# Unfold, grouped 1x1 convolution, attention-like product and pooled max over images

A Trainium2 kernel in raw Bass, and a series of changes to it. Each change is traced through the code, then its result is given.

The kernel runs eight images through a software pipeline in which each call of `image(n, ...)` does the convolution and all but the last `y` transpose of image `n` while it finishes image `n - 1`, with six middle images in a `Fori` loop of two images per trip. TensorE does the matmuls and transposes into PSUM. ScalarE rounds most values to a high part, VectorE subtracts to get the low part and forms the box sums and outputs, GpSimd forms `t1` and `t2`, and the sync engine issues all loads and stores. Most buffers (`xn`, `t1`, `t2`, `box_hi`, `out_sb`, `xg_raw`) have two slots chosen by image, half or group parity. Hand-written semaphores order everything, with thresholds computed from the image number, such as 8 halves or 16 box steps per image.

## The reference

~~~python
import numpy as np
import jax
import jax.numpy as jnp
def _softmax(x, axis=-1):
    return jax.nn.softmax(x, axis=axis)
def _gelu(x):
    return jax.nn.gelu(x, approximate=True)
def _silu(x):
    return jax.nn.silu(x)
def _sigmoid(x):
    return jax.nn.sigmoid(x)
def _layernorm(x, axis=-1, eps=1e-5):
    m = jnp.mean(x, axis=axis, keepdims=True)
    v = jnp.var(x, axis=axis, keepdims=True)
    return (x - m) / jnp.sqrt(v + eps)
def _scatter_add(tgt, idx, src, axis=0):
    return tgt.at[idx].add(src)
def _segment_sum(src, seg, n):
    return jax.ops.segment_sum(src, seg, n)
kernel_name = 'mk_conv_seq_d1_conv_nchw128_aab832'
def setup_inputs(seed: int = 0):
    np.random.seed(seed)
    _w = jnp.asarray
    def _rec_inputs():
        import jax
        import jax.numpy as jnp
        _gk = jax.random.key(seed)
        x = -0.0002928 + 1 * jax.random.normal(jax.random.fold_in(_gk, 1), (8, 128, 64, 64), jnp.float32)
        return x
    x = _rec_inputs()
    def _L0_conv_setup():
        import math
        import jax, jax.numpy as jnp
        import numpy as np
        def _unfold(x, kh, kw, dh, dw, ph, pw):
            n, c, h, w = x.shape
            xp = jnp.pad(x, ((0, 0), (0, 0), (ph, ph), (pw, pw)))
            patches = jnp.stack([xp[:, :, i * dh:i * dh + h, j * dw:j * dw + w] for i in range(kh) for j in range(kw)], axis=2)
            return patches
        key = jax.random.key(seed)
        k1, k2, k3, k4 = jax.random.split(key, 4)
        n, c, h, w = (8, 128, 64, 64)
        x = jax.random.normal(k1, (n, c, h, w), dtype=jnp.float32)
        p1_w = 0.1 * jax.random.normal(k2, (1, c, h, 1), dtype=jnp.float32)
        p7_w = jax.random.normal(k3, (c, c), dtype=jnp.float32) / np.sqrt(c)
        p10_w = jax.random.normal(k4, (c * 21, c // 4), dtype=jnp.float32) / np.sqrt(c // 4)
        return {'x': x, 'p1_w': p1_w, 'p7_w': p7_w, 'p10_w': p10_w}
    _L0_conv_all = _L0_conv_setup()
    _L0_conv_in = {k: v for k, v in _L0_conv_all.items() if k in ('p1_w', 'p7_w', 'p10_w', )}
    del _L0_conv_all
    return {
        "x": x,
        "L0_conv_p1_w": _L0_conv_in["p1_w"],
        "L0_conv_p7_w": _L0_conv_in["p7_w"],
        "L0_conv_p10_w": _L0_conv_in["p10_w"],
    }
def reference(x, L0_conv_p1_w, L0_conv_p7_w, L0_conv_p10_w):
    import jax
    import jax.numpy as jnp
    def _L0_conv_ref(x, p1_w, p7_w, p10_w):
        import math
        import jax, jax.numpy as jnp
        import numpy as np
        def _unfold(x, kh, kw, dh, dw, ph, pw):
            n, c, h, w = x.shape
            xp = jnp.pad(x, ((0, 0), (0, 0), (ph, ph), (pw, pw)))
            patches = jnp.stack([xp[:, :, i * dh:i * dh + h, j * dw:j * dw + w] for i in range(kh) for j in range(kw)], axis=2)
            return patches
        n, c, h, w = x.shape
        g = 4
        t1 = p1_w * x
        t2 = x + t1
        t4 = jax.nn.relu(x)
        t5 = _unfold(x, 3, 7, 1, 1, 1, 3)
        t7 = jnp.einsum('oc,nchw->nohw', p7_w, t4)
        t8 = _unfold(t7, 1, 5, 1, 3, 0, 6)
        t9 = x[:, :, None] - t8
        xg = t2.reshape(n, g, c // g, h, w)
        wg = p10_w.reshape(g, c * 21 // g, c // g)
        t10 = jnp.einsum('ngihw,goi->ngohw', xg, wg).reshape(n, c * 21, h, w)
        t1f = t1.reshape(n, c, h * w)
        t5f = t5.reshape(n, c * 21, h * w)
        t11 = jnp.einsum('nck,nmk->ncm', t1f, t5f) / math.sqrt(h * w)
        t12 = t9.mean(2)
        t13 = jnp.einsum('ncm,nmk->nck', t11, t10.reshape(n, c * 21, h * w))
        t13 = t13.reshape(n, c, h, w) / math.sqrt(c * 21)
        return jnp.maximum(t13, t12)
    def _gn(v, G=32, eps=1e-5):
        B_, C_, H_, W_ = v.shape
        g = v.reshape(B_, G, C_ // G, H_, W_)
        m = jnp.mean(g, axis=(2, 3, 4), keepdims=True)
        s = jnp.var(g, axis=(2, 3, 4), keepdims=True)
        return ((g - m) / jnp.sqrt(s + eps)).reshape(v.shape)
    def _ln_c(v, eps=1e-6):
        m = jnp.mean(v, axis=1, keepdims=True)
        s = jnp.var(v, axis=1, keepdims=True)
        return (v - m) / jnp.sqrt(s + eps)
    def _ln_t(v, eps=1e-5):
        m = jnp.mean(v, axis=-1, keepdims=True)
        s = jnp.var(v, axis=-1, keepdims=True)
        return (v - m) / jnp.sqrt(s + eps)
    def _to_tokens(v):
        B_, C_, H_, W_ = v.shape
        return v.reshape(B_, C_, H_ * W_).transpose(0, 2, 1)
    def _from_tokens(t, like):
        B_, C_, H_, W_ = like.shape
        return t.transpose(0, 2, 1).reshape(B_, C_, H_, W_)
    x = _L0_conv_ref(x, L0_conv_p1_w, L0_conv_p7_w, L0_conv_p10_w)
    return x
_drawn_inputs = setup_inputs
def setup_inputs(seed=0):
    import zlib
    import numpy as np
    out = dict(_drawn_inputs(seed))
    spreads = {}
    factors = {}
    for name, (base, spread) in spreads.items():
        noise = np.random.default_rng([zlib.crc32(name.encode()), seed]).standard_normal(out[name].shape)
        drawn = base * np.exp(spread * noise) if base else spread * noise
        out[name] = jnp.asarray(drawn.astype(out[name].dtype))
    for name, factor in factors.items():
        out[name] = (out[name] * factor).astype(out[name].dtype)
    return out
~~~

## The kernel

This version passes the check below.

~~~python
from contextlib import ExitStack
import concourse.bass as bass
from concourse import mybir
P = 128
N_IMG, C, H, W = 8, 128, 64, 64
GROUPS = 4
CG = C // GROUPS
KH, KW = 3, 7
TAPS = KH * KW
PIX = H * W
HALF = 512
ROWS, COLS = 16, 32
UNITS = 8
FS = 4
BH, BW = 33, 35
XG = BH * BW
JH, JW = 2, 4
LO, RB_W = 3, 38
PS_W = 35
SCALE = 1.0 / ((H * W) ** 0.5 * (C * TAPS) ** 0.5)
FIFTH = -1.0 / 5.0
F32 = mybir.dt.float32
F32R = mybir.dt.float32r
ALU = mybir.AluOpType
ACT = mybir.ActivationFunctionType
EXTRAS = {
    0: [], 1: [],
    2: [("T", 0), ("F", 0), ("T", 1)],
    3: [("T", 2), ("F", 1), ("T", 3)],
    4: [("F", 2), ("T", 4), ("F", 3)],
    5: [("T", 5), ("F", 4), ("T", 6)],
    6: [("F", 5), ("T", 7), ("F", 6)],
    7: [("F", 7)],
}
def conv_seq_kernel(nc, x_nat, x_conv, p1, p7T, p10, ident_in, out):
    with ExitStack() as ctx:
        def sb(name, shape, dt=F32):
            return ctx.enter_context(nc.sbuf_tensor(name, shape, dt))
        def psum(name, shape):
            return ctx.enter_context(nc.psum_tensor(name, shape, F32))
        def sem(name):
            return ctx.enter_context(nc.semaphore(name))
        conv_w_hi = sb("conv_w_hi", [P, GROUPS, JH, JW, P], F32R)
        conv_w_lo = sb("conv_w_lo", [P, GROUPS, JH, JW, P], F32R)
        p7_raw = sb("p7_raw", [P, P])
        p7_hi = sb("p7_hi", [P, P], F32R)
        p7_lo = sb("p7_lo", [P, P], F32R)
        ident = sb("ident", [P, P])
        p1_sb = sb("p1_sb", [P, H])
        p1_plus = sb("p1_plus", [P, H])
        xg_raw = sb("xg_raw", [P, 2, XG])
        xg_hi = sb("xg_hi", [P, 2, XG], F32R)
        xg_lo = sb("xg_lo", [P, 2, XG], F32R)
        xn = sb("xn", [P, 2, FS, 2 * HALF])
        t1 = sb("t1", [P, 2, HALF])
        t1T = sb("t1T", [P, 2, 4, 4, 2, P], F32R)
        y_sb = sb("y_sb", [P, 2, HALF])
        yT_hi = sb("yT_hi", [P, 2, 4, 4, GROUPS * CG], F32R)
        yT_lo = sb("yT_lo", [P, 2, 4, 4, GROUPS * CG], F32R)
        a_cross = sb("a_cross", [P, P])
        aT = sb("aT", [P, P])
        aT_hi = sb("aT_hi", [P, P], F32R)
        aT_lo = sb("aT_lo", [P, P], F32R)
        relu_pad = sb("relu_pad", [P, 2, ROWS, RB_W])
        pair_sum = sb("pair_sum", [P, 2, ROWS, PS_W])
        box = sb("box", [P, 2, ROWS, COLS])
        box_hi = sb("box_hi", [P, 2, HALF], F32R)
        box_lo = sb("box_lo", [P, 2, HALF], F32R)
        t2 = sb("t2", [P, 2, HALF])
        t2_hi = sb("t2_hi", [P, 2, HALF], F32R)
        t2_lo = sb("t2_lo", [P, 2, HALF], F32R)
        out_sb = sb("out_sb", [P, 2, HALF])
        w_raw = xn[:, 1, :, :].rearrange("p f k -> p (f k)")[:, 0:GROUPS * TAPS * CG]
        w_hi = yT_hi[:].rearrange("p q t r m -> p (q t r m)")[:, 0:GROUPS * TAPS * CG]
        w_lo = yT_lo[:].rearrange("p q t r m -> p (q t r m)")[:, 0:GROUPS * TAPS * CG]
        ps_conv = psum("ps_conv", [P, 2, HALF])
        ps_y = psum("ps_y", [P, HALF])
        ps_t = psum("ps_t", [P, HALF])
        ps_p7 = psum("ps_p7", [P, 2, HALF])
        ps_t13 = psum("ps_t13", [P, 2, HALF])
        ps_a = ps_p7[:, 0, 0:2 * P]
        w_loaded = sem("w_loaded")
        small_loaded = sem("small_loaded")
        xg_loaded = [sem(f"xg_loaded{i}") for i in range(2)]
        xn_loaded = [[sem(f"xn_loaded{p}{f}") for f in range(FS)] for p in range(2)]
        w_zeroed = sem("w_zeroed")
        w_hi_ready = sem("w_hi_ready")
        w_lo_ready = sem("w_lo_ready")
        w_placed = sem("w_placed")
        p1_plus_ready = sem("p1_plus_ready")
        p7h_ready = sem("p7h_ready")
        p7l_ready = sem("p7l_ready")
        relu_zeroed = sem("relu_zeroed")
        xh_ready = sem("xh_ready")
        xl_ready = sem("xl_ready")
        conv_done = sem("conv_done")
        y_copied = sem("y_copied")
        ytr_done = sem("ytr_done")
        yth_ready = sem("yth_ready")
        ytl_ready = sem("ytl_ready")
        t1_ready = sem("t1_ready")
        ttr_done = sem("ttr_done")
        tth_ready = sem("tth_ready")
        ttl_ready = sem("ttl_ready")
        a_done = sem("a_done")
        a_cross_ready = sem("a_cross_ready")
        aT_steps = sem("aT_steps")
        relu_ready = sem("relu_ready")
        box_steps = sem("box_steps")
        boxh_ready = sem("boxh_ready")
        boxl_ready = sem("boxl_ready")
        t2_ready = sem("t2_ready")
        t2h_ready = sem("t2h_ready")
        t2l_ready = sem("t2l_ready")
        p7_done = sem("p7_done")
        t13_done = sem("t13_done")
        base_ready = sem("base_ready")
        out_ready = sem("out_ready")
        stored = [sem(f"stored{i}") for i in range(2)]
        AT_STEPS = 3
        BOX_STEPS = 4
        W_PLACE_ENGINES = 3
        def wait(eng, s, value):
            if not (isinstance(value, int) and value <= 0):
                eng.wait_ge(s, value)
        def images(eng, run):
            run(0, 0, 0, True, False)
            with eng.Fori(0, (N_IMG - 2) // 2) as i:
                run(2 * i + 1, i, 1, True, True)
                run(2 * i + 2, i + 1, 0, True, True)
            run(N_IMG - 1, (N_IMG - 1) // 2, 1, True, True)
            run(N_IMG, N_IMG // 2, 0, False, True)
        block = ctx.enter_context(nc.Block())
        @block.sync
        def _(sp):
            def load_group(n, kk, g):
                wait(sp, xh_ready, 4 * n + g - 1)
                wait(sp, xl_ready, 4 * n + g - 1)
                sp.dma_start(xg_raw[:, g % 2, :], x_conv[n, g, :, :]).then_inc(xg_loaded[g % 2], 16)
            def load_chunk(n, par, f, before):
                if before is not None:
                    sp.wait_ge(out_ready, 8 * before + 2 * f + 2)
                sp.dma_start(xn[:, par, f, :], x_nat[n, :, f, :]).then_inc(xn_loaded[par][f], 16)
            def store(n, h):
                wait(sp, out_ready, 8 * n + h + 1)
                sp.dma_start(out[n, :, h // 2, (h % 2) * HALF:(h % 2 + 1) * HALF],
                             out_sb[:, h % 2, :]).then_inc(stored[h % 2], 16)
            for s in stored:
                sp.sem_inc(s, 16)
            w_src = p10.rearrange("(g c t) i -> c g (t i)", g=GROUPS, t=TAPS)
            for b in range(4):
                sp.dma_start(w_raw[CG * b:CG * (b + 1), :].rearrange("p (g m) -> p g m", g=GROUPS),
                             w_src).then_inc(w_loaded, 16)
            load_group(0, 0, 0)
            sp.dma_start(p1_sb[:], p1).then_inc(small_loaded, 16)
            sp.dma_start(ident[:], ident_in).then_inc(small_loaded, 16)
            sp.dma_start(p7_raw[:], p7T).then_inc(small_loaded, 16)
            load_group(0, 0, 1)
            for f in range(FS):
                load_chunk(0, 0, f, None)
            def image(n, k, par, conv, fin):
                more = not isinstance(n, int) or n < N_IMG - 1
                if isinstance(n, int) and n == 0:
                    wait(sp, w_hi_ready, 1)
                    wait(sp, w_lo_ready, 1)
                if conv:
                    load_group(n, 0, 2)
                    load_group(n, 0, 3)
                if more:
                    load_group(n + 1, 0, 0)
                if fin:
                    store(n - 1, 0)
                if more:
                    load_group(n + 1, 0, 1)
                if fin:
                    store(n - 1, 1)
                for f in range(FS):
                    if more:
                        load_chunk(n + 1, 1 - par, f, n - 1 if fin else None)
                    if fin and f < FS - 1:
                        store(n - 1, 2 * f + 2)
                        store(n - 1, 2 * f + 3)
            images(sp, image)
            for s in stored:
                sp.wait_ge(s, 16 * 4 * N_IMG + 16)
        @block.gpsimd
        def _(pool):
            nc.gpsimd.memset(conv_w_hi[:].bitcast(F32), 0.0).then_inc(w_zeroed, 1)
            nc.gpsimd.memset(conv_w_lo[:].bitcast(F32), 0.0).then_inc(w_zeroed, 1)
            nc.gpsimd.memset(relu_pad[:], 0.0).then_inc(relu_zeroed, 1)
            def by_rows(src, f):
                return src[:, ROWS * f:ROWS * (f + 1)].unsqueeze(2).broadcast_to([P, ROWS, COLS])
            def half_of(par, h):
                return xn[:, par, h // 2, (h % 2) * HALF:(h % 2 + 1) * HALF].rearrange("p (a b) -> p a b", a=ROWS)
            def t1_half(n, k, par, h):
                wait(pool, ttr_done, 8 * n + h - 1)
                pool.wait_ge(xn_loaded[par][h // 2], 16 * k + 16)
                nc.gpsimd.tensor_tensor(t1[:, h % 2, :].rearrange("p (a b) -> p a b", a=ROWS),
                                        half_of(par, h), by_rows(p1_sb, h // 2), ALU.mult).then_inc(t1_ready, 1)
            def t2_half(m, par, h):
                if h >= 2:
                    pool.wait_ge(t2h_ready, 8 * m + h - 1)
                    pool.wait_ge(t2l_ready, 8 * m + h - 1)
                else:
                    pool.wait_ge(ytr_done, 8 * m + 8)
                nc.gpsimd.tensor_tensor(t2[:, h % 2, :].rearrange("p (a b) -> p a b", a=ROWS),
                                        half_of(par, h), by_rows(p1_plus, h // 2), ALU.mult).then_inc(t2_ready, 1)
            pool.wait_ge(small_loaded, 48)
            pool.wait_ge(p1_plus_ready, 1)
            def image(n, k, par, conv, fin):
                for kind, h in (("t2", 0), ("t2", 1), ("t1", 0), ("t1", 1), ("t1", 2), ("t2", 2), ("t1", 3),
                                ("t2", 3), ("t1", 4), ("t2", 4), ("t2", 5), ("t1", 5), ("t1", 6), ("t2", 6),
                                ("t1", 7), ("t2", 7)):
                    if kind == "t1" and conv:
                        t1_half(n, k, par, h)
                    if kind == "t2" and fin:
                        t2_half(n - 1, 1 - par, h)
            images(pool, image)
        @block.scalar
        def _(act):
            def copy(dst, src):
                return nc.scalar.activation(dst, src, ACT.Copy)
            def split_group(n, s, kk):
                act.wait_ge(xg_loaded[s], 16 * kk + 16)
                copy(xg_hi[:, s, :], xg_raw[:, s, :]).then_inc(xh_ready, 1)
            def relu(m, k, par, f):
                if f:
                    act.wait_ge(box_steps, BOX_STEPS * (4 * m + f))
                act.wait_ge(xn_loaded[par][f], 16 * k + 16)
                nc.scalar.activation(relu_pad[:, :, :, LO:LO + COLS],
                                     xn[:, par, f, :].rearrange("p (w a b) -> p w a b", w=2, a=ROWS),
                                     ACT.Relu).then_inc(relu_ready, 1)
            def prepare(m, h):
                if h >= 2:
                    act.wait_ge(t13_done, 8 * m + h - 1)
                act.wait_ge(box_steps, BOX_STEPS * (4 * m + h // 2 + 1))
                copy(box_hi[:, h % 2, :], box[:, h % 2, :, :].rearrange("p a b -> p (a b)")).then_inc(boxh_ready, 1)
                act.wait_ge(t2_ready, 8 * m + h + 1)
                copy(t2_hi[:, h % 2, :], t2[:, h % 2, :]).then_inc(t2h_ready, 1)
            def y_high(idx, u):
                wait(act, ytr_done, idx + 1)
                copy(yT_hi[:, u % 2, :, :, CG * (u // 2):CG * (u // 2 + 1)],
                     ps_y[:].rearrange("p (t r i) -> p t r i", t=4, r=4)).then_inc(yth_ready, 1)
            act.wait_ge(w_loaded, 64)
            copy(w_hi, w_raw).then_inc(w_hi_ready, 1)
            act.wait_ge(small_loaded, 48)
            copy(p7_hi[:], p7_raw[:]).then_inc(p7h_ready, 1)
            split_group(0, 0, 0)
            act.wait_ge(w_zeroed, 2)
            act.wait_ge(w_hi_ready, 1)
            place_blocks(nc, copy, conv_w_hi, w_hi, 0, w_placed)
            split_group(0, 1, 0)
            act.wait_ge(relu_zeroed, 1)
            def image(n, k, par, conv, fin):
                for u in range(UNITS):
                    if conv:
                        act.wait_ge(conv_done, 8 * n + u + 1)
                        wait(act, ytr_done, 8 * n + u - 1)
                        copy(y_sb[:, u % 2, :], ps_conv[:, u % 2, :]).then_inc(y_copied, 1)
                    if u == 0:
                        if fin:
                            y_high(8 * n - 1, UNITS - 1)
                            m, mk, mpar = n - 1, k - 1 + par, 1 - par
                            relu(m, mk, mpar, 0)
                            prepare(m, 0)
                            prepare(m, 1)
                            relu(m, mk, mpar, 1)
                    if u == 1 and fin:
                        act.wait_ge(a_done, n)
                        nc.scalar.activation(a_cross[:], ps_a[:, P:2 * P], ACT.Copy,
                                             scale=SCALE).then_inc(a_cross_ready, 1)
                    if u > 0 and conv:
                        y_high(8 * n + u - 1, u - 1)
                    for kind, h in EXTRAS[u]:
                        if kind == "T" and conv:
                            act.wait_ge(ttr_done, 8 * n + h + 1)
                            q, r = h // 2 % 2, h // 4 * 2 + h % 2
                            copy(t1T[:, q, :, r, 0, :],
                                 ps_t[:].rearrange("p (t c) -> p t c", t=4)).then_inc(tth_ready, 1)
                        if kind == "F" and fin and h + 2 < 8:
                            prepare(m, h + 2)
                    if u in (2, 4) and fin:
                        relu(m, mk, mpar, u // 2 + 1)
                    if u % 2 and conv:
                        g = u // 2 + 2
                        if g < GROUPS or not isinstance(n, int) or n < N_IMG - 1:
                            split_group(n, g % 2, 2 * n + g // 2)
            images(act, image)
        @block.vector
        def _(dve):
            def low(dst, exact, high):
                return nc.vector.tensor_tensor(dst, exact, high.bitcast(F32), ALU.subtract)
            def split_group(idx, s):
                dve.wait_ge(xh_ready, idx + 1)
                low(xg_lo[:, s, :], xg_raw[:, s, :], xg_hi[:, s, :]).then_inc(xl_ready, 1)
            def box_sums(m, f):
                base = BOX_STEPS * (4 * m + f)
                dve.wait_ge(relu_ready, 4 * m + f + 1)
                nc.vector.tensor_tensor(pair_sum[:, 0], relu_pad[:, 0, :, 0:PS_W],
                                        relu_pad[:, 1, :, 1:1 + PS_W], ALU.add).then_inc(box_steps, 1)
                nc.vector.tensor_tensor(pair_sum[:, 1], relu_pad[:, 1, :, 0:PS_W],
                                        relu_pad[:, 0, :, 2:2 + PS_W], ALU.add).then_inc(box_steps, 1)
                if f:
                    dve.wait_ge(boxh_ready, 8 * m + 2 * f)
                    dve.wait_ge(boxl_ready, 8 * m + 2 * f)
                dve.wait_ge(box_steps, base + 2)
                nc.vector.tensor_tensor(box[:], pair_sum[:, :, :, 0:COLS],
                                        pair_sum[:, :, :, LO:LO + COLS], ALU.add).then_inc(box_steps, 1)
                dve.wait_ge(box_steps, base + 3)
                nc.vector.tensor_tensor(box[:], box[:], relu_pad[:, :, :, 2 * LO:2 * LO + COLS],
                                        ALU.add).then_inc(box_steps, 1)
            def prepare(m, h):
                dve.wait_ge(boxh_ready, 8 * m + h + 1)
                low(box_lo[:, h % 2, :], box[:, h % 2, :, :].rearrange("p a b -> p (a b)"),
                    box_hi[:, h % 2, :]).then_inc(boxl_ready, 1)
                dve.wait_ge(t2h_ready, 8 * m + h + 1)
                low(t2_lo[:, h % 2, :], t2[:, h % 2, :], t2_hi[:, h % 2, :]).then_inc(t2l_ready, 1)
            def y_low(idx, u):
                dve.wait_ge(yth_ready, idx + 1)
                high = yT_hi[:, u % 2, :, :, CG * (u // 2):CG * (u // 2 + 1)]
                low(yT_lo[:, u % 2, :, :, CG * (u // 2):CG * (u // 2 + 1)],
                    ps_y[:].rearrange("p (t r i) -> p t r i", t=4, r=4), high).then_inc(ytl_ready, 1)
            def output_half(m, h, par):
                dve.wait_ge(p7_done, 8 * m + h + 1)
                dve.wait_ge(stored[h % 2], 16 * (4 * m + h // 2) + 16)
                nc.vector.scalar_tensor_tensor(
                    out=out_sb[:, h % 2, :], in0=ps_p7[:, h % 2, :], scalar=FIFTH,
                    in1=xn[:, par, h // 2, (h % 2) * HALF:(h % 2 + 1) * HALF],
                    op0=ALU.mult, op1=ALU.add).then_inc(base_ready, 1)
                dve.wait_ge(t13_done, 8 * m + h + 1)
                dve.wait_ge(base_ready, 8 * m + h + 1)
                nc.vector.tensor_tensor(out_sb[:, h % 2, :], ps_t13[:, h % 2, :], out_sb[:, h % 2, :],
                                        ALU.max).then_inc(out_ready, 1)
            dve.wait_ge(small_loaded, 48)
            nc.vector.tensor_scalar_add(p1_plus[:], p1_sb[:], 1.0).then_inc(p1_plus_ready, 1)
            dve.wait_ge(w_hi_ready, 1)
            low(w_lo, w_raw, w_hi).then_inc(w_lo_ready, 1)
            dve.wait_ge(p7h_ready, 1)
            low(p7_lo[:], p7_raw[:], p7_hi[:]).then_inc(p7l_ready, 1)
            split_group(0, 0)
            dve.wait_ge(w_zeroed, 2)
            dve.wait_ge(w_lo_ready, 1)
            place_blocks(nc, nc.vector.tensor_copy, conv_w_lo, w_lo, 0, w_placed)
            split_group(1, 1)
            def image(n, k, par, conv, fin):
                m, mpar = n - 1, 1 - par
                for u in range(UNITS):
                    if u == 0 and fin:
                        y_low(8 * n - 1, UNITS - 1)
                        box_sums(m, 0)
                        prepare(m, 0)
                        prepare(m, 1)
                    if u == 1 and fin:
                        dve.wait_ge(a_cross_ready, n)
                        nc.vector.scalar_tensor_tensor(
                            out=aT[:], in0=ps_a[:, 0:P], scalar=SCALE, in1=a_cross[:],
                            op0=ALU.mult, op1=ALU.add).then_inc(aT_steps, 1)
                        dve.wait_ge(aT_steps, AT_STEPS * m + 1)
                        nc.vector.tensor_copy(aT_hi[:], aT[:]).then_inc(aT_steps, 1)
                        dve.wait_ge(aT_steps, AT_STEPS * m + 2)
                        low(aT_lo[:], aT[:], aT_hi[:]).then_inc(aT_steps, 1)
                    if u > 0 and conv:
                        y_low(8 * n + u - 1, u - 1)
                    if u == 1 and fin:
                        box_sums(m, 1)
                    for kind, h in EXTRAS[u]:
                        if kind == "T" and conv:
                            dve.wait_ge(tth_ready, 8 * n + h + 1)
                            q, r = h // 2 % 2, h // 4 * 2 + h % 2
                            low(t1T[:, q, :, r, 1, :], ps_t[:].rearrange("p (t c) -> p t c", t=4),
                                t1T[:, q, :, r, 0, :]).then_inc(ttl_ready, 1)
                        if kind == "F" and fin:
                            output_half(m, h, mpar)
                            if h + 2 < 8:
                                prepare(m, h + 2)
                    if u in (3, 4) and fin:
                        box_sums(m, u - 1)
                    if u % 2 and conv:
                        g = u // 2 + 2
                        if g < GROUPS or not isinstance(n, int) or n < N_IMG - 1:
                            dve.wait_ge(conv_done, 8 * n + u + 1)
                            split_group(4 * n + g, g % 2)
            images(dve, image)
        @block.tensor
        def _(pe):
            def products(dst, w_parts, x_parts, start, stop):
                (wh, wl), (xh, xl) = w_parts, x_parts
                nc.tensor.matmul(dst, wh, xh, start=start, stop=False)
                nc.tensor.matmul(dst, wh, xl, start=False, stop=False)
                return nc.tensor.matmul(dst, wl, xh, start=False, stop=stop)
            def conv_unit(n, u):
                g, q = u // 2, u % 2
                pe.wait_ge(xh_ready, 4 * n + g + 1)
                pe.wait_ge(xl_ready, 4 * n + g + 1)
                wait(pe, y_copied, 8 * n + u - 1)
                xs = [part[:, g % 2, :].rearrange("p (a b) -> p a b", a=BH) for part in (xg_hi, xg_lo)]
                for jh in range(JH):
                    for jw in range(JW):
                        view = [x[:, q * ROWS + jh:q * ROWS + jh + ROWS, jw:jw + COLS] for x in xs]
                        last = products(ps_conv[:, q, :].rearrange("p (a b) -> p a b", a=ROWS),
                                        (conv_w_hi[:, g, jh, jw, :], conv_w_lo[:, g, jh, jw, :]), view,
                                        start=(jh == 0 and jw == 0), stop=(jh == JH - 1 and jw == JW - 1))
                last.then_inc(conv_done, 1)
            def transpose_y(idx, u):
                pe.wait_ge(y_copied, idx + 1)
                wait(pe, ytl_ready, idx)
                wait(pe, yth_ready, idx)
                for t in range(4):
                    last = nc.tensor.transpose(ps_y[:, P * t:P * (t + 1)],
                                               y_sb[:, u % 2, P * t:P * (t + 1)], ident[:])
                last.then_inc(ytr_done, 1)
            def transpose_t1(idx, h):
                pe.wait_ge(t1_ready, idx + 1)
                wait(pe, ttl_ready, idx)
                wait(pe, tth_ready, idx)
                for t in range(4):
                    last = nc.tensor.transpose(ps_t[:, P * t:P * (t + 1)],
                                               t1[:, h % 2, P * t:P * (t + 1)], ident[:])
                last.then_inc(ttr_done, 1)
            def y_times_t1(m):
                pe.wait_ge(yth_ready, 8 * m + 8)
                pe.wait_ge(ytl_ready, 8 * m + 8)
                pe.wait_ge(tth_ready, 8 * m + 8)
                pe.wait_ge(ttl_ready, 8 * m + 8)
                tiles = [(q, t, r) for q in range(2) for t in range(4) for r in range(4)]
                for i, (q, t, r) in enumerate(tiles):
                    nc.tensor.matmul(ps_a[:, :], yT_hi[:, q, t, r, :],
                                     t1T[:, q, t, r, :, :].rearrange("p s c -> p (s c)"),
                                     start=(i == 0), stop=False)
                    last = nc.tensor.matmul(ps_a[:, P:2 * P], yT_lo[:, q, t, r, :], t1T[:, q, t, r, 0, :],
                                            start=False, stop=(i == len(tiles) - 1))
                last.then_inc(a_done, 1)
            def output_half(m, h):
                s = h % 2
                pe.wait_ge(boxh_ready, 8 * m + h + 1)
                pe.wait_ge(boxl_ready, 8 * m + h + 1)
                if h >= 2:
                    pe.wait_ge(out_ready, 8 * m + h - 1)
                pe.wait_ge(aT_steps, AT_STEPS * m + AT_STEPS)
                products(ps_p7[:, s, :], (p7_hi[:], p7_lo[:]), (box_hi[:, s, :], box_lo[:, s, :]),
                         True, True).then_inc(p7_done, 1)
                pe.wait_ge(t2h_ready, 8 * m + h + 1)
                pe.wait_ge(t2l_ready, 8 * m + h + 1)
                products(ps_t13[:, s, :], (aT_hi[:], aT_lo[:]), (t2_hi[:, s, :], t2_lo[:, s, :]),
                         True, True).then_inc(t13_done, 1)
            pe.wait_ge(w_placed, 2)
            pe.wait_ge(p7h_ready, 1)
            pe.wait_ge(p7l_ready, 1)
            pe.wait_ge(small_loaded, 48)
            def image(n, k, par, conv, fin):
                for u in range(UNITS):
                    if conv:
                        conv_unit(n, u)
                    if u == 0 and fin:
                        transpose_y(8 * n - 1, UNITS - 1)
                    if u == 1 and fin:
                        y_times_t1(n - 1)
                    if u > 0 and conv:
                        transpose_y(8 * n + u - 1, u - 1)
                    for kind, h in EXTRAS[u]:
                        if kind == "T" and conv:
                            transpose_t1(8 * n + h, h)
                        if kind == "F" and fin:
                            output_half(n - 1, h)
            images(pe, image)
def place_blocks(nc, copy, blocks, taps, first, done):
    src = taps.rearrange("p (g t i) -> p g t i", g=GROUPS, t=TAPS)
    last = None
    for b in range(4):
        u, v = b // 2, b % 2
        for r in range(4):
            rh, rw = r // 2, r % 2
            js = [j for j in range(JW) if 0 <= 2 * j + v - rw < KW]
            for jh in range(JH):
                dh = 2 * jh + u - rh
                if not 0 <= dh < KH:
                    continue
                lo = KW * dh + 2 * js[0] + v - rw
                last = copy(blocks[CG * b:CG * (b + 1), :, jh, js[0]:js[-1] + 1, CG * r:CG * (r + 1)],
                            src[CG * b:CG * (b + 1), :, lo:lo + 2 * len(js) - 1:2, :])
    last.then_inc(done, 1)
def kernel(**inputs):
    import numpy as np
    import concourse.bacc as bacc
    from concourse.bass_utils import run_bass_kernel_spmd
    x = np.asarray(inputs["x"])
    p1 = np.asarray(inputs["L0_conv_p1_w"])
    p7 = np.asarray(inputs["L0_conv_p7_w"])
    p10 = np.asarray(inputs["L0_conv_p10_w"])
    x_nat = np.ascontiguousarray(
        x.reshape(N_IMG, C, 2, ROWS, 2, COLS, 2).transpose(0, 1, 4, 2, 6, 3, 5)).reshape(N_IMG, C, FS, 2 * HALF)
    xp = np.pad(x, ((0, 0), (0, 0), (1, 1), (3, 3)))
    x_conv = np.ascontiguousarray(
        xp.reshape(N_IMG, GROUPS, CG, BH, 2, BW, 2).transpose(0, 1, 4, 6, 2, 3, 5)).reshape(N_IMG, GROUPS, P, XG)
    arrays = {
        "x_nat": x_nat,
        "x_conv": x_conv,
        "p1": np.ascontiguousarray(p1.reshape(C, H // 2, 2).transpose(0, 2, 1)).reshape(C, H),
        "p7T": np.ascontiguousarray(p7.T),
        "p10": np.ascontiguousarray(p10),
        "identity": np.eye(P, dtype=np.float32),
    }
    nc = bacc.Bacc("TRN2", target_bir_lowering=False, num_devices=1)
    args = [nc.dram_tensor(name, a.shape, F32, kind="ExternalInput").ap() for name, a in arrays.items()]
    out = nc.dram_tensor("out", (N_IMG, C, FS, 2 * HALF), F32, kind="ExternalOutput").ap()
    conv_seq_kernel(nc, *args, out)
    result = run_bass_kernel_spmd(nc, [arrays], core_ids=[0]).results[0]["out"]
    return np.ascontiguousarray(
        result.reshape(N_IMG, C, 2, 2, 2, ROWS, COLS).transpose(0, 1, 3, 5, 2, 6, 4)).reshape(N_IMG, C, H, W)
~~~

## The check

Each version is built for the chip and then run in the instruction-level simulator with its race detector on. The run must end, and the outputs must be finite and agree with the reference within bounds. A version can fail by a data race (a PSUM bank conflict among them), a semaphore race, a deadlock, NaN or inf, wrong values, a read of memory that it has not written, or a refusal by the build. The simulator fills memory that was never written with NaN and refuses most reads of bytes that still belong to an earlier tile.

## Change 1, to the kernel above

~~~diff
--- before.py
+++ after.py
@@ -145,8 +145,6 @@
                 wait(sp, out_ready, 8 * n + h + 1)
                 sp.dma_start(out[n, :, h // 2, (h % 2) * HALF:(h % 2 + 1) * HALF],
                              out_sb[:, h % 2, :]).then_inc(stored[h % 2], 16)
-            for s in stored:
-                sp.sem_inc(s, 16)
             w_src = p10.rearrange("(g c t) i -> c g (t i)", g=GROUPS, t=TAPS)
             for b in range(4):
                 sp.dma_start(w_raw[CG * b:CG * (b + 1), :].rearrange("p (g m) -> p g m", g=GROUPS),
@@ -182,7 +180,7 @@
                         store(n - 1, 2 * f + 3)
             images(sp, image)
             for s in stored:
-                sp.wait_ge(s, 16 * 4 * N_IMG + 16)
+                sp.wait_ge(s, 16 * 4 * N_IMG)
         @block.gpsimd
         def _(pool):
             nc.gpsimd.memset(conv_w_hi[:].bitcast(F32), 0.0).then_inc(w_zeroed, 1)
@@ -198,11 +196,8 @@
                 nc.gpsimd.tensor_tensor(t1[:, h % 2, :].rearrange("p (a b) -> p a b", a=ROWS),
                                         half_of(par, h), by_rows(p1_sb, h // 2), ALU.mult).then_inc(t1_ready, 1)
             def t2_half(m, par, h):
-                if h >= 2:
-                    pool.wait_ge(t2h_ready, 8 * m + h - 1)
-                    pool.wait_ge(t2l_ready, 8 * m + h - 1)
-                else:
-                    pool.wait_ge(ytr_done, 8 * m + 8)
+                wait(pool, t2h_ready, 8 * m + max(h - 1, 0))
+                wait(pool, t2l_ready, 8 * m + max(h - 1, 0))
                 nc.gpsimd.tensor_tensor(t2[:, h % 2, :].rearrange("p (a b) -> p a b", a=ROWS),
                                         half_of(par, h), by_rows(p1_plus, h // 2), ALU.mult).then_inc(t2_ready, 1)
             pool.wait_ge(small_loaded, 48)
@@ -224,15 +219,13 @@
                 act.wait_ge(xg_loaded[s], 16 * kk + 16)
                 copy(xg_hi[:, s, :], xg_raw[:, s, :]).then_inc(xh_ready, 1)
             def relu(m, k, par, f):
-                if f:
-                    act.wait_ge(box_steps, BOX_STEPS * (4 * m + f))
+                wait(act, box_steps, BOX_STEPS * (4 * m + f))
                 act.wait_ge(xn_loaded[par][f], 16 * k + 16)
                 nc.scalar.activation(relu_pad[:, :, :, LO:LO + COLS],
                                      xn[:, par, f, :].rearrange("p (w a b) -> p w a b", w=2, a=ROWS),
                                      ACT.Relu).then_inc(relu_ready, 1)
             def prepare(m, h):
-                if h >= 2:
-                    act.wait_ge(t13_done, 8 * m + h - 1)
+                wait(act, t13_done, 8 * m + max(h - 1, 0))
                 act.wait_ge(box_steps, BOX_STEPS * (4 * m + h // 2 + 1))
                 copy(box_hi[:, h % 2, :], box[:, h % 2, :, :].rearrange("p a b -> p (a b)")).then_inc(boxh_ready, 1)
                 act.wait_ge(t2_ready, 8 * m + h + 1)
@@ -300,9 +293,8 @@
                                         relu_pad[:, 1, :, 1:1 + PS_W], ALU.add).then_inc(box_steps, 1)
                 nc.vector.tensor_tensor(pair_sum[:, 1], relu_pad[:, 1, :, 0:PS_W],
                                         relu_pad[:, 0, :, 2:2 + PS_W], ALU.add).then_inc(box_steps, 1)
-                if f:
-                    dve.wait_ge(boxh_ready, 8 * m + 2 * f)
-                    dve.wait_ge(boxl_ready, 8 * m + 2 * f)
+                wait(dve, boxh_ready, 8 * m + 2 * f)
+                wait(dve, boxl_ready, 8 * m + 2 * f)
                 dve.wait_ge(box_steps, base + 2)
                 nc.vector.tensor_tensor(box[:], pair_sum[:, :, :, 0:COLS],
                                         pair_sum[:, :, :, LO:LO + COLS], ALU.add).then_inc(box_steps, 1)
@@ -322,7 +314,7 @@
                     ps_y[:].rearrange("p (t r i) -> p t r i", t=4, r=4), high).then_inc(ytl_ready, 1)
             def output_half(m, h, par):
                 dve.wait_ge(p7_done, 8 * m + h + 1)
-                dve.wait_ge(stored[h % 2], 16 * (4 * m + h // 2) + 16)
+                wait(dve, stored[h % 2], 16 * (4 * m + h // 2))
                 nc.vector.scalar_tensor_tensor(
                     out=out_sb[:, h % 2, :], in0=ps_p7[:, h % 2, :], scalar=FIFTH,
                     in1=xn[:, par, h // 2, (h % 2) * HALF:(h % 2 + 1) * HALF],
~~~

The change drops the initial `sem_inc` on `stored`, lowers the waits that counted it, and replaces several conditional waits with the `wait` helper. Two things are to be checked: whether `output_half` writes each `out_sb` half only after that half's previous store has landed, and whether each rewritten wait that evaluates to zero inside `Fori` passes without blocking.

`stored[h % 2]` now starts at 0, and `store` adds 16 for each transfer out of `out_sb[:, h % 2, :]`, four per image. Ahead of `output_half(m, h)` stand `4 * m + h // 2` stores from that half, and `wait(dve, stored[h % 2], 16 * (4 * m + h // 2))` asks for every one. The next store from a half waits for the `out_ready` behind this write, so each semaphore has at most one transfer in flight. The Trainium skill's page "DMA: Bandwidth & Descriptors" states that the full 16 means all data has landed. Eight images give 512, the closing threshold.

In the first trip `m` is `2 * i`, a register expression worth 0. `wait` skips only Python integers, so a wait for at least 0 is emitted, and no count lies below 0. For later images these lines ask for whole totals of image `m - 1`: `8 * m` on `t2h_ready`, `t2l_ready`, `t13_done`, `boxh_ready` and `boxl_ready`, `16 * m` on `box_steps`. All those increments belong to `image(m)` or earlier calls, while the waits stand in `image(m + 1)`. In `t2_half` these counts replace the `ytr_done` wait for halves 0 and 1: both readers of each `t2` slot have finished, and Pool waited for chunk 0 of `xn` in `t1_half` during `image(m)`.

Verdict: it passes the check.

Result: the version passed the check.

## Change 2, to the kernel above

~~~diff
--- before.py
+++ after.py
@@ -198,11 +198,8 @@
                 nc.gpsimd.tensor_tensor(t1[:, h % 2, :].rearrange("p (a b) -> p a b", a=ROWS),
                                         half_of(par, h), by_rows(p1_sb, h // 2), ALU.mult).then_inc(t1_ready, 1)
             def t2_half(m, par, h):
-                if h >= 2:
-                    pool.wait_ge(t2h_ready, 8 * m + h - 1)
-                    pool.wait_ge(t2l_ready, 8 * m + h - 1)
-                else:
-                    pool.wait_ge(ytr_done, 8 * m + 8)
+                wait(pool, t2h_ready, 8 * m + max(h - 1, 0))
+                wait(pool, t2l_ready, 8 * m + max(h - 1, 0))
                 nc.gpsimd.tensor_tensor(t2[:, h % 2, :].rearrange("p (a b) -> p a b", a=ROWS),
                                         half_of(par, h), by_rows(p1_plus, h // 2), ALU.mult).then_inc(t2_ready, 1)
             pool.wait_ge(small_loaded, 48)
~~~

The change makes `t2_half` wait on `t2h_ready` and `t2l_ready` for every half, replacing the `ytr_done` wait used for the first two. Two things are to be checked: whether both readers of a `t2` half have finished with the previous image's data before it is overwritten, and whether the `xn` data read for halves 0 and 1 is loaded without the `ytr_done` wait.

`t2[:, h % 2, :]` has two readers, both in `prepare`: ScalarE copies it to `t2_hi` and adds to `t2h_ready`, then VectorE forms `t2_lo` and adds to `t2l_ready`. Each semaphore gains 8 per image. For halves 0 and 1 both thresholds are `8 * m`, so halves 6 and 7 of image `m - 1`, the last users of the two slots, have been read by both engines. For `h >= 2` the threshold `8 * m + h - 1` is met when half `h - 2` is done. At `m = 0` the register holds 0 and the wait passes. The last increments come from `prepare(m - 1, 7)` in unit 6 of the preceding call, fed by `t2` work that Pool issued earlier.

Pool ran `t1_half` for image `m` in that preceding call, and its `pool.wait_ge(xn_loaded[par][h // 2], 16 * k + 16)` for chunk 0 stands earlier in the same instruction stream. The reload of chunk 0 waits for `out_ready` at `8 * m + 2`, which needs `t13_done` for half 1 and therefore both `t2` halves.

Verdict: it passes the check.

Result: the version passed the check.

## Change 3, on top of change 1

~~~diff
--- before.py
+++ after.py
@@ -145,6 +145,8 @@
                 wait(sp, out_ready, 8 * n + h + 1)
                 sp.dma_start(out[n, :, h // 2, (h % 2) * HALF:(h % 2 + 1) * HALF],
                              out_sb[:, h % 2, :]).then_inc(stored[h % 2], 16)
+            for s in stored:
+                sp.sem_inc(s, 16)
             w_src = p10.rearrange("(g c t) i -> c g (t i)", g=GROUPS, t=TAPS)
             for b in range(4):
                 sp.dma_start(w_raw[CG * b:CG * (b + 1), :].rearrange("p (g m) -> p g m", g=GROUPS),
@@ -410,6 +412,7 @@
                                                t1[:, h % 2, P * t:P * (t + 1)], ident[:])
                 last.then_inc(ttr_done, 1)
             def y_times_t1(m):
+                wait(pe, out_ready, 8 * m)
                 pe.wait_ge(yth_ready, 8 * m + 8)
                 pe.wait_ge(ytl_ready, 8 * m + 8)
                 pe.wait_ge(tth_ready, 8 * m + 8)
~~~

The change adds an initial `sem_inc` of 16 on each `stored` semaphore and an `out_ready` wait at the start of `y_times_t1`. Two things are to be checked: whether the `stored` thresholds in `output_half` and at the sync block's end still require every store they guard to have landed, and whether the `out_ready` count can be reached before `y_times_t1` without a cyclic wait.

`sp.sem_inc(s, 16)` puts each `stored` semaphore at 16 before any store, while `output_half` still waits for `16 * (4 * m + h // 2)`, a count without that 16. For image 0, half 0 is written to `out_sb[:, 0, :]`, and `store(0, 0)` reads it and lifts `stored[0]` from 16 to 32 on landing. Half 2 writes the same slot next. Its threshold is 16 * 1 = 16, true from the start. Its `p7_done` wait leads back through TensorE to VectorE's own `out_ready`, never to the store. The DMA read and VectorE's `scalar_tensor_tensor` write of `out_sb` are unordered, and the store can carry half 2's bytes.

The closing wait has the same fault: 512 against a final 528 leaves each last store uncovered. It stands at the program's end, so the unordered write in `image(1)` is met first.

The wait in `y_times_t1(m)` closes no circle. It asks for `8 * m`, completed by VectorE's half 7 in unit 7 of `image(m)`, whose TensorE inputs precede this call.

Verdict: it fails with a data race.

Result: the version failed with a data race.

~~~text
RaceCondition: Single-core race (core 0)
WRITE(out_sb) without proper synchronization with prior op READ(out_sb) that updates stored0 to 32, but this WRITE only waited on stored0 >= 0. The prior op is SDMA packets on HWDGE queue of SP (qSPDynamicHW) engines 0,1,2,3,4,5,6,7,8,9,10,11,12,13,14,15 (#24 on engine 0).
Prior Instruction I-138 :  SP DMACopy out=[dt.float32@out_set:R[SP_tmp_136][[4096, 128], [1, 512]], R64[SP_bcreg1_lo:SP_bcreg1_hi]] in=[dt.float32@out_sb_set:[[1024, 128], [1, 512]], R64[SP_bcreg1_lo:SP_bcreg1_hi]] queue=qSPDynamicHW mode=Copy oob_is_err=True cce_op=AluOpType.bypass single_packet=False ant_dge_precooked=True  update:S[stored0]+=16
[cut]
~~~

## Change 4, to the kernel above

~~~diff
--- before.py
+++ after.py
@@ -24,13 +24,14 @@
 ALU = mybir.AluOpType
 ACT = mybir.ActivationFunctionType
 EXTRAS = {
-    0: [], 1: [],
-    2: [("T", 0), ("F", 0), ("T", 1)],
-    3: [("T", 2), ("F", 1), ("T", 3)],
-    4: [("F", 2), ("T", 4), ("F", 3)],
-    5: [("T", 5), ("F", 4), ("T", 6)],
-    6: [("F", 5), ("T", 7), ("F", 6)],
-    7: [("F", 7)],
+    0: [],
+    1: [("T", 0)],
+    2: [("T", 1), ("F", 0)],
+    3: [("T", 2), ("F", 1)],
+    4: [("T", 3), ("F", 2)],
+    5: [("T", 4), ("F", 3)],
+    6: [("F", 4), ("T", 5), ("F", 5)],
+    7: [("T", 6), ("F", 6), ("T", 7), ("F", 7)],
 }
 def conv_seq_kernel(nc, x_nat, x_conv, p1, p7T, p10, ident_in, out):
     with ExitStack() as ctx:
@@ -209,7 +210,7 @@
             pool.wait_ge(p1_plus_ready, 1)
             def image(n, k, par, conv, fin):
                 for kind, h in (("t2", 0), ("t2", 1), ("t1", 0), ("t1", 1), ("t1", 2), ("t2", 2), ("t1", 3),
-                                ("t2", 3), ("t1", 4), ("t2", 4), ("t2", 5), ("t1", 5), ("t1", 6), ("t2", 6),
+                                ("t2", 3), ("t1", 4), ("t2", 4), ("t1", 5), ("t2", 5), ("t1", 6), ("t2", 6),
                                 ("t1", 7), ("t2", 7)):
                     if kind == "t1" and conv:
                         t1_half(n, k, par, h)
@@ -373,8 +374,8 @@
                             output_half(m, h, mpar)
                             if h + 2 < 8:
                                 prepare(m, h + 2)
-                    if u in (3, 4) and fin:
-                        box_sums(m, u - 1)
+                    if u in (3, 5) and fin:
+                        box_sums(m, (u + 1) // 2)
                     if u % 2 and conv:
                         g = u // 2 + 2
                         if g < GROUPS or not isinstance(n, int) or n < N_IMG - 1:
~~~

The change spreads the `EXTRAS` entries differently over the units, swaps `t1` and `t2` of half 5 on gpsimd, and moves the last `box_sums` to unit 5. Two things are to be checked: whether the new orders on all engines leave no cyclic wait, and whether `t1T` is overwritten by the earlier first `t1` transpose only after `y_times_t1` has read it.

`box_sums(m, 3)` overwrites `box` after `boxh_ready` and `boxl_ready` reach `8 * m + 6`, which `prepare(m, 5)` supplies behind `("F", 3)`. That entry is now in unit 5, and VectorE runs `box_sums(m, 3)` after unit 5's extras. Its `relu_ready` comes from ScalarE's unit 4, whose `box_steps` wait needs `box_sums(m, 2)` from unit 3. `prepare(m, 6)` needs `box_steps` at `16 * m + 16` and follows in unit 6. On GpSimd, `t1` half 5 waits for transpose 3 (unit 4), and `t2` half 5 is needed in unit 5. The tightest link is `t2` half 7: it sits behind `t1` half 7, which waits for transpose 5, and unit 6 places `("T", 5)` before `("F", 5)`. Every wait points to earlier work.

In unit 1 TensorE issues `y_times_t1(n - 1)` before `transpose_t1(8 * n, 0)`. ScalarE passes `act.wait_ge(a_done, n)` before its extras, and `a_done` rides on the final matmul; the Trainium skill's "TensorE: Matmul & The Clock Gate" says matmuls complete in program order. VectorE's low write follows `tth_ready`. All `t1T` reads are finished.

Verdict: it passes the check.

Result: the version passed the check.

## Change 5, to the kernel above

~~~diff
--- before.py
+++ after.py
@@ -300,9 +300,8 @@
                                         relu_pad[:, 1, :, 1:1 + PS_W], ALU.add).then_inc(box_steps, 1)
                 nc.vector.tensor_tensor(pair_sum[:, 1], relu_pad[:, 1, :, 0:PS_W],
                                         relu_pad[:, 0, :, 2:2 + PS_W], ALU.add).then_inc(box_steps, 1)
-                if f:
-                    dve.wait_ge(boxh_ready, 8 * m + 2 * f)
-                    dve.wait_ge(boxl_ready, 8 * m + 2 * f)
+                wait(dve, boxh_ready, 8 * m + 2 * f)
+                wait(dve, boxl_ready, 8 * m + 2 * f)
                 dve.wait_ge(box_steps, base + 2)
                 nc.vector.tensor_tensor(box[:], pair_sum[:, :, :, 0:COLS],
                                         pair_sum[:, :, :, LO:LO + COLS], ALU.add).then_inc(box_steps, 1)
~~~

The change makes `box_sums` wait on `boxh_ready` and `boxl_ready` for every `f`, through the `wait` helper, where it previously skipped `f` equal to 0. Two things are to be checked: whether the counts at `f` equal to 0 are reached by work issued before that point, and whether the wait passes when its register expression evaluates to zero in the first `Fori` iteration.

`boxh_ready` and `boxl_ready` each gain 8 per finished image, one per call of `prepare`. At `f` equal to 0 the thresholds are `8 * m`, all halves of image `m - 1`. The last of these is `prepare(m - 1, 7)`, which both engines run behind `("F", 5)` in unit 6 of `image(m)`. The new wait stands in unit 0 of `image(m + 1)`. VectorE's own `prepare(m - 1, 7)` already passed `dve.wait_ge(boxh_ready, 8 * m + h + 1)` with these arguments, which is the same count `8 * m`. Its `boxl_ready` increment is attached to an instruction already issued on VectorE's queue. Neither count depends on anything after the wait.

In the first trip, `run(2 * i + 1, i, 1, True, True)` gives `m = 2 * i`, so the value is a register expression rather than a Python integer. `wait` therefore emits the instruction with threshold 0, and a count of 0 satisfies "at least 0". For `f` from 1 to 3 the thresholds `8 * m + 2 * f` are the ones the kernel had, and the closing call uses the integer 56.

Verdict: it passes the check.

Result: the version passed the check.

## Change 6, on top of change 1

~~~diff
--- before.py
+++ after.py
@@ -219,7 +219,8 @@
                 act.wait_ge(xg_loaded[s], 16 * kk + 16)
                 copy(xg_hi[:, s, :], xg_raw[:, s, :]).then_inc(xh_ready, 1)
             def relu(m, k, par, f):
-                wait(act, box_steps, BOX_STEPS * (4 * m + f))
+                if f:
+                    act.wait_ge(box_steps, BOX_STEPS * (4 * m + f))
                 act.wait_ge(xn_loaded[par][f], 16 * k + 16)
                 nc.scalar.activation(relu_pad[:, :, :, LO:LO + COLS],
                                      xn[:, par, f, :].rearrange("p (w a b) -> p w a b", w=2, a=ROWS),
@@ -410,6 +411,7 @@
                                                t1[:, h % 2, P * t:P * (t + 1)], ident[:])
                 last.then_inc(ttr_done, 1)
             def y_times_t1(m):
+                wait(pe, out_ready, 8 * m)
                 pe.wait_ge(yth_ready, 8 * m + 8)
                 pe.wait_ge(ytl_ready, 8 * m + 8)
                 pe.wait_ge(tth_ready, 8 * m + 8)
~~~

The change makes `relu` skip its `box_steps` wait when `f` is 0 and adds an `out_ready` wait at the start of `y_times_t1`. Two things are to be checked: whether `relu_pad` is rewritten for a new image only after the previous image's last `box_sums` has read it, and whether the `out_ready` count in `y_times_t1` can be reached without a cyclic wait.

`relu(m, ..., 0)` runs on ScalarE in unit 0 of `image(m + 1)` and overwrites `relu_pad`. The last readers for image `m - 1` are the additions of `box_sums(m - 1, 3)`, whose final step brings `box_steps` to 16 * m. ScalarE had already waited for that count: `prepare(m - 1, 6)`, behind `("F", 4)` in unit 5 of `image(m)`, contains `act.wait_ge(box_steps, BOX_STEPS * (4 * m + h // 2 + 1))`. With its own arguments this is 4 * (4 * (m - 1) + 4) = 16 * m. The skipped wait repeated a condition already met on the same stream. For image 0 the earlier writer is the memset, covered by `act.wait_ge(relu_zeroed, 1)`.

`out_ready` gains 8 per image, and `y_times_t1(m)` asks for `8 * m` in unit 1 of `image(m + 1)`. The eighth increment for image `m - 1` is VectorE's `output_half` for half 7, in unit 7 of `image(m)`. It needs TensorE's half 7 from that unit, ahead of this wait, and the store of half 5, which depends only on earlier halves and splits. At `m = 0` the register threshold is 0 and passes.

Verdict: it passes the check.

Result: the version passed the check.
